# A change to a kernel

A Trainium2 kernel in raw Bass. Each change is traced through the code before it is run; then its result is given, and at the end why.

## The inputs

From the reference program:

~~~python
kernel_name = 'mk_xattn_ffn_d2_seqx_r4_9ff374'
~~~

The reference program's inputs, by name, type and shape:

~~~text
x: float32 [2, 512, 1024]
ctx_4096: float32 [2, 1024, 1024]
mask_BxSxS2_ff0: float32 [2, 512, 1024]
L0_xattn_x1_scale: float32 [1]
L0_xattn_x1_zp: float32 [1]
L0_xattn_x2_scale: float32 [1]
L0_xattn_x2_zp: float32 [1]
L0_ffn_W: float32 [1024, 1024]
L0_ffn_b: float32 [1024]
L0_ffn_A: float32 [8, 16, 1024]
L0_ffn_B: float32 [8, 1024, 16]
L0_ffn_router_W: float32 [8, 1024]
L0_ffn_router_b: float32 [8]
L1_xattn_wq: float32 [1024, 4096]
L1_xattn_wk: float32 [1024, 1024]
L1_xattn_wv: float32 [1024, 1024]
L1_xattn_wo: float32 [4096, 1024]
L1_ffn_W_up: float32 [1024, 1024]
L1_ffn_gate_w: float32 [4, 1024]
L1_ffn_expert_bias: float32 [4]
L1_ffn_lora_A: float32 [4, 8, 1024]
L1_ffn_lora_B: float32 [4, 1024, 8]
~~~

## The kernel

This version passes the check below. Parts that the changes do not touch are left out, as marked.

~~~python
from contextlib import ExitStack
import concourse.bass as bass
from concourse import mybir
F32 = mybir.dt.float32
F32R = mybir.dt.float32r
BF16 = mybir.dt.bfloat16
F16 = mybir.dt.float16
I32 = mybir.dt.int32
ALU = mybir.AluOpType
ACT = mybir.ActivationFunctionType
AX = mybir.AxisListType.X
MAGIC = 12582912.0
EPS = 1e-5
LOWEST = -3.4028234663852886e38
class Signal:
    def __init__(self, nc, ctx, name, order, step=1):
        self.sem = ctx.enter_context(nc.semaphore(name))
        self.step = step
        self.value = {key: (n + 1) * step for n, key in enumerate(order)}
        self.last = len(order) * step
    def __getitem__(self, key):
        return self.value[key]
def fl(ap):
    return ap.rearrange("p a b -> p (a b)")
def f32(ap):
    return ap.bitcast(F32)
def mm3(e, dst, lh, ll, rh, rl, start, stop):
    e.matmul(dst, ll, rh, start=start, stop=False)
    e.matmul(dst, lh, rl, start=False, stop=False)
    return e.matmul(dst, lh, rh, start=False, stop=stop)
def build(nc, A, out):
    with ExitStack() as ctx:
        build_in(nc, ctx, A, out)
RAW = (
# ... lines 35 to 39 left out
RAW_SLOT = {key: int(slot) for key, slot in (one.split(":") for one in RAW.split())}
RAW_ORDER = list(RAW_SLOT)
RAW_BEFORE = {}
# ... lines 43 to 45 left out
SPLIT_ORDER = (
# ... lines 47 to 50 left out
LO_ON_POOL = [f"w{n}" for n in range(4, 32, 2) if n != 18]
LO_ON_DVE = [key for key in SPLIT_ORDER if key not in LO_ON_POOL]
KS = [s for s in range(64) if s // 2 % 2 == 1]
VS = [s for s in range(64) if s // 2 % 2 == 0]
KV_BANKS = [0, 1, 2, 3, 6]
LNS = (
# ... lines 57 to 59 left out
LN_AT = {key: n for n, key in enumerate(LNS)}
TEMP = {("x", i): (0, 1, 2, 0)[i % 4] for i in range(8)}
# ... lines 62 to 66 left out
FFN_BANKS = [[0, 1], [2, 6], [3, 4]] + [[0, 1], [2, 3]] * 2 + [[0, 1]]
W_ORDER = [("q", n) for n in range(8)]
# ... lines 69 to 73 left out
W_AT = {key: n for n, key in enumerate(W_ORDER)}
W_SLOT = [n % 4 if n < 250 else 2 + n % 2 for n in range(len(W_ORDER))]
W_BEFORE = {n: max([m for m in range(n) if W_SLOT[m] == W_SLOT[n]], default=None) for n in range(len(W_ORDER))}
UP_AT = {(62, 2): 0, (62, 3): 1, (63, 0): 2, (63, 1): 3, (63, 2): 4, (63, 3): 5, (64, 0): 6, (64, 1): 7}
UP_LOAD_AT = {(62, 0): 0, (62, 1): 1, (62, 2): 2, (62, 3): 3, (63, 0): 4, (63, 1): 5, (63, 2): 6, (63, 3): 7}
def build_in(nc, ctx, A, out):
    def alloc(stack, name, shape, dt=F32):
        return stack.enter_context(nc.sbuf_tensor(name, shape, dt))
    def signal(name, order, step=1):
        return Signal(nc, ctx, name, list(order), step)
    ps = ctx.enter_context(nc.psum_tensor("ps", [128, 8, 512], F32))
    k_d = nc.dram_tensor("k_scratch", [16, 128, 2, 1024], F32, kind="Internal").ap()
    v_d = nc.dram_tensor("v_scratch", [16, 128, 2, 1024], F16, kind="Internal").ap()
    h_d = nc.dram_tensor("h_scratch", [2, 128, 8, 2, 512], F32, kind="Internal").ap()
    x2_d = nc.dram_tensor("x2_scratch", [8, 128, 1024], F32, kind="Internal").ap()
    x3_d = nc.dram_tensor("x3_scratch", [8, 128, 1024], F32, kind="Internal").ap()
    def bank(b):
        return ps[:, b, :]
    def pair(b):
        return fl(ps[:, b:b + 2, :])
    identf = alloc(ctx, "identf", [128, 128])
    sm = alloc(ctx, "sm", [128, 4, 20])
    scal = alloc(ctx, "scal", [128, 16])
    small = alloc(ctx, "small", [128, 128])
    vsc = alloc(ctx, "vsc", [128, 24])
    one = ExitStack()
    x_lo = alloc(one, "x_lo", [128, 4, 1024])
    raw = alloc(one, "raw", [128, 3, 1024])
    spare = alloc(one, "spare", [128, 2, 1024], F32R)
    x_hi = alloc(one, "x_hi", [128, 4, 1024])
    slots = alloc(one, "slots", [128, 8, 2, 1024], F32R)
    wh = alloc(one, "wh", [128, 2, 1024], F32R)
    wl = alloc(one, "wl", [128, 2, 1024], F32R)
    cosk = alloc(one, "cosk", [128, 1024])
    sink = alloc(one, "sink", [128, 1024])
    u_sb = alloc(one, "u_sb", [128, 2, 512])
    t_sb = alloc(one, "t_sb", [128, 512])
    khl = alloc(one, "khl", [128, 2, 2, 512], F32R)
    ctab = alloc(one, "ctab", [128, 1024])
    tmp = alloc(one, "tmp", [128, 3, 1024])
    kv = ExitStack()
    vhl_sb = alloc(kv, "vhl_sb", [128, 2, 2, 512], F16)
    kv.close()
    ts_sb = alloc(one, "ts_sb", [128, 2, 512], F32R)
    l0 = ExitStack()
# ... lines 119 to 125 left out
    h2h = alloc(h2, "h2h", [128, 8, 512], F32R)
    h2l = alloc(h2, "h2l", [128, 8, 512], F32R)
# ... lines 128 to 186 left out
    def x_tile(i):
        return x_lo[:, i, :] if i < 4 else x_hi[:, i - 4, :]
    def slot(c, hl):
        s = c % 9
        if s == 6:
            return spare[:, hl, :]
        return slots[:, s if s < 6 else s - 1, hl, :]
    def vhl(o, hl):
        return vhl_sb[:, o, hl, :]
    def temp(key):
        t = TEMP[key]
        return cosk[:, :] if t == 3 else tmp[:, t, :]
    def split_dst(key, hl):
        n = int(key[1:])
        if key[0] == "c":
            return slot(n, hl)
        return (wl if hl else wh)[:, n % 2, :]
    def raw_src(key):
        n = int(key[1:])
        if key[0] == "x":
            return A["ctx"][n // 8, n % 8]
        if key[0] == "c":
            return A["ctxT"][n // 8, n % 8] if n < 16 else A["W"][n - 16]
        if n < 32:
            return A["wv" if n % 2 == 0 else "wk"][n % 16 // 2]
        return A["loraA"] if n == 32 else A["loraB"]
    def hT(k, hl):
        return hTa[:, k, hl, :] if k < 4 else hTb[:, k - 4, hl, :]
    def hT_part(w):
        return hTa[:, 2 * w:2 * w + 2, :, :] if w < 2 else hTb[:, 2 * w - 4:2 * w - 2, :, :]
    def w_dst(key, hl):
        if key[0] == "q":
            return (wql if hl else wqh)[:, key[1] % 3, :]
        return (wol if hl else woh)[:, key[1] % 2, key[2], :]
    def w_src(key):
        if key[0] == "q":
            return A["wq"][key[1] // 2 % 32, :, key[1] % 2 * 512:key[1] % 2 * 512 + 512]
        head = (2 * ((key[1] - 2) // 2) + key[2]) % 32
        return A["wo"][head, :, key[1] % 2 * 512:key[1] % 2 * 512 + 512]
    def up(k, hl):
        t, j = [(upa, 0), (upa, 1), (upb, 0), (upc, 0), (upc, 1), (upd, 0), (upe, 0), (upe, 1)][k]
        return t[:, j, hl, :]
    def gate_bank(i):
        return 5 if i < 2 else 7
    def raw3(k):
        return (raw3a, raw3b, raw3c)[k % 3][:, :]
    def has_wo(q):
        return 2 <= q < 66
    def steps():
        for s in range(64):
            if s % 32 == 0:
                yield [0 + s, 1 + s, 2 + s, 3 + s]
            elif s % 32 > 3:
                yield [s]
    def group_order(group):
        if len(group) == 1:
            return [(k, s) for k in range(8) for s in group]
        first, second = group[:2], group[2:]
        out = [(0, s) for s in first]
        for k in range(1, 8):
            out += [(k, s) for s in first] + [(k - 1, s) for s in second]
        return out + [(7, s) for s in second]
    def halves_done(s):
        return [s - 2, s - 1] if s % 4 == 2 else []
    X_NORM_AT = {0: 0, 8: 1, 12: 2, 16: 3, 25: 4, 36: 5, 40: 6, 44: 7}
    X_QUANTISE_AT = {6: 0, 10: 1, 14: 2, 18: 3, 26: 4, 38: 5, 42: 6, 46: 7}
    A_TURN_AT = {9: 0, 14: 1, 18: 2, 22: 3, 29: 4, 41: 5, 45: 6, 50: 7}
    C_LOAD_AT = {4: 1, 6: 2, 8: 3, 10: 4, 12: 5, 14: 6, 16: 7, 20: 8, 24: 9, 38: 11, 40: 12, 42: 13, 44: 14, 46: 15}
    C_QUANTISE_AT = {0: 0, 5: 1, 7: 2, 9: 3, 11: 4, 13: 5, 15: 6, 17: 7, 25: 8, 27: 9, 37: 10, 39: 11, 41: 12, 43: 13,
                     45: 14, 47: 15}
    L0_AT = {24: 0, 53: 1}
    FFN_NORM_AT = {49: 0, 55: 1, 57: 2, 59: 3}
    FFN_TURN_AT = {56: 0, 59: 1}
    BIAS_AT = {56: 0, 57: 1, 60: 2, 61: 3}
# ... lines 261 to 271 left out
    t_htr = signal("t_htr", [("f", 0), ("f", 1), ("f", 2), ("f", 3), ("f", 4), ("h", 0), ("h", 1), ("f", 5), ("h", 2),
                             ("f", 6), ("h", 3), ("f", 7), ("h", 4), ("h", 5), ("h", 6), ("h", 7)])
# ... lines 274 to 299 left out
    v_h2 = signal("v_h2", range(8))
    v_rt = signal("v_rt", [(b, j) for b in range(2) for j in range(8)])
# ... lines 302 to 325 left out
    a_h2 = signal("a_h2", range(8))
# ... lines 327 to 367 left out
    def lo_done(e, key):
        if key[0] == "x":
            e.wait_ge(v_bq.sem, v_bq[key])
        elif key in LO_ON_DVE:
            e.wait_ge(v_lo.sem, v_lo[key])
        else:
            e.wait_ge(p_lo.sem, p_lo[key])
    def weights_split(e):
        e.wait_ge(p_lo.sem, p_lo.last)
        e.wait_ge(v_lo.sem, v_lo.last)
    def sync_program(e):
        def load_raw(key):
            if key in RAW_BEFORE:
                lo_done(e, RAW_BEFORE[key])
            r = RAW_SLOT[key]
            e.dma_start(raw[:, r, :], raw_src(key)).then_inc(d_raw[r].sem, 16)
        def load(name, dst):
            e.dma_start(dst, A[name]).then_inc(d_const[name].sem, 16)
        def store(s):
            o = s % 2
            dst = (k_d if s in KS else v_d)[s // 32 * 8 + s % 32 // 4, :, :, o * 512:o * 512 + 512]
            if s in KS:
                e.wait_ge(p_klo.sem, p_klo[s])
                e.dma_start(dst, f32(khl[:, o, :, :])).then_inc(d_khl[o].sem, 16)
            else:
                e.wait_ge(v_klo.sem, v_klo[s])
                e.dma_start(dst, vhl_sb[:, o, :, :]).then_inc(d_vhl[o].sem, 16)
        for key in ("w0", "c0", "c1", "w1", "c2", "c3", "c4", "c5", "c6", "c7"):
# ... lines 396 to 459 left out
        def store_x2(i):
            e.wait_ge(v_x2.sem, v_x2[i, 1])
            e.dma_start(x2_d[i], x_tile(i)).then_inc(d_x[i].sem, 16)
        def store_h(tile):
            b, i = tile // 4, tile % 4
            for j in range(2):
                e.wait_ge(v_klo.sem, v_klo[tile, j])
                for hl in range(2):
                    e.dma_start(h_d[b, :, 4 * j:4 * j + 4, hl, i * 128:i * 128 + 128],
                                f32(khl[:, j, hl, :]).rearrange("p (k t) -> p k t", k=4)).then_inc(d_khl[j].sem, 16)
        def load_w(key):
            n = W_AT[key]
            if W_BEFORE[n] is not None:
                e.wait_ge(p_wlo.sem, p_wlo[W_BEFORE[n]])
            e.dma_start(araw[:, W_SLOT[n], :], w_src(key)).then_inc(d_ar[W_SLOT[n]].sem, 16)
        def load_h(b, w):
            e.wait_ge(d_khl[w // 2].sem, d_khl[w // 2][4 * b + 3, 1])
            e.dma_start(f32(hT_part(w)), h_d[b, :, 2 * w:2 * w + 2, :, :]).then_inc(d_h[w].sem, 16)
        def load_k(G):
            if G < 16:
                if G > 1:
                    e.wait_ge(t_s.sem, t_s[16 * (G - 2) + 15])
                e.dma_start(f32(ksb[:, G % 2, :, :]), k_d[G]).then_inc(d_k[G % 2].sem, 16)
        def load_v(G):
            if G < 16:
                if G > 0:
                    e.wait_ge(t_av.sem, t_av[4 * (G - 1) + 3])
                e.dma_start_transpose(vsb[:, :, :], v_d[G].rearrange("p a b -> p (a b)")).then_inc(d_v.sem, 16)
        def turn_p(n):
            H, i = n // 4, n % 4
            e.wait_ge(v_pl.sem, v_pl[n])
            if H > 1:
                e.wait_ge(t_av.sem, t_av[H - 2])
            e.dma_start_transpose(pT[:, H % 2, :, i * 128:i * 128 + 128], pp[:, n % 3, :]).then_inc(d_pt[i].sem, 16)
        def load_mask(b, i):
            e.dma_start(mask[:, i, :], A["mask"][b * 4 + i]).then_inc(d_m[i].sem, 16)
        def load_x3(i):
            e.wait_ge(d_xs[i % 4].sem, d_xs[i % 4][i // 4])
            if i >= 3:
                e.wait_ge(v_y.sem, v_y[i - 3, 1])
            e.dma_start(x3[:, i % 3, :], x3_d[i]).then_inc(d_x3[i % 3].sem, 16)
        def load_up(k):
            if k > 2:
                e.wait_ge(p_up.sem, p_up[k - 3])
            elif k == 0:
                e.wait_ge(p_wlo.sem, p_wlo[W_AT["o", 62, 1]])
            elif k == 1:
                e.wait_ge(p_qlo.sem, p_qlo.last)
            else:
                e.wait_ge(v_qr.sem, v_qr.last)
            e.dma_start(raw3(k), A["up"][k]).then_inc(d_r3[k % 3].sem, 16)
# ... lines 511 to 556 left out
        for o in range(2):
            e.wait_ge(d_khl[o].sem, d_khl[o].last)
            e.wait_ge(d_vhl[o].sem, d_vhl[o].last)
        e.wait_ge(t_htr.sem, t_htr.last)
        load_v(0)
        turn_p(0)
# ... lines 563 to 618 left out
    def tensor_program(e):
# ... lines 620 to 640 left out
        def a_turn(tile):
            e.wait_ge(a_rs.sem, a_rs[tile])
            if tile == 0:
                e.wait_ge(d_const["identb"].sem, 16)
            else:
                e.wait_ge(a_a1T.sem, a_a1T[tile - 1])
            if tile == 4:
                e.wait_ge(v_l0.sem, v_l0[0, 6, 0])
            pb = bank(7).bitcast(BF16)
            for k in range(8):
                m = e.transpose(pb[:, k * 128:k * 128 + 128], a_sb[:, tile % 2, k * 128:k * 128 + 128], identb[:, :])
            m.then_inc(t_atr.sem, 1)
        def l0_product(b):
# ... lines 654 to 663 left out
            for n in range(8):
# ... lines 665 to 672 left out
                m.then_inc(t_l0.sem, 1)
        def turn_tile(key, bk):
            e.wait_ge(v_h.sem, v_h[key])
            for j in range(8):
                m = e.transpose(ps[:, bk + j // 4, j % 4 * 128:j % 4 * 128 + 128], temp(key)[:, j * 128:j * 128 + 128],
                                identf[:, :])
            m.then_inc(t_htr.sem, 1)
        def ffn_turn(tile):
            if 0 < tile < 4 or tile > 4:
                e.wait_ge(v_h2.sem, v_h2[tile - 1])
            elif tile == 0:
                e.wait_ge(d_const["identf"].sem, 16)
                e.wait_ge(v_l0.sem, v_l0[1, 7, 0])
            else:
                e.wait_ge(v_x2.sem, v_x2[1, 1])
                e.wait_ge(v_ts.sem, v_ts[0])
            turn_tile(("f", tile), 4 if tile < 4 else 6)
        def h_turn(tile):
            if tile:
                e.wait_ge(v_klo.sem, v_klo[tile - 1, 1])
            else:
                e.wait_ge(v_x2.sem, v_x2[2, 1])
            turn_tile(("h", tile), 4)
        def router_end(b):
            e.wait_ge(v_rt.sem, v_rt[b, 2])
            if b == 0:
                e.wait_ge(d_const["rw"].sem, 16)
                e.wait_ge(d_const["rb"].sem, 16)
                e.wait_ge(a_a1T.sem, a_a1T[7])
            else:
                e.wait_ge(v_h2.sem, v_h2[7])
            for k in range(8):
                m = e.matmul(ps[:, 7 - b, 0:8], temp(("r", b))[:, k * 128:k * 128 + 128], small[:, 64 + k * 8:72 + k * 8],
                             start=k == 0, stop=k == 7)
            m.then_inc(t_rt.sem, 1)
# ... lines 708 to 716 left out
        def lora_t(b):
            if b == 0:
                e.wait_ge(a_hi.sem, a_hi["w32"])
                e.wait_ge(v_lo.sem, v_lo["w32"])
                e.wait_ge(v_l0.sem, v_l0[1, 6, 0])
                e.wait_ge(v_rt.sem, v_rt[0, 3])
            e.wait_ge(v_h2.sem, v_h2[4 * b + 3])
            for k in range(8):
                m = mm3(e, bank(7), wh[:, 0, k * 128:k * 128 + 128], wl[:, 0, k * 128:k * 128 + 128], h2h[:, k, :],
                        h2l[:, k, :], k == 0, k == 7)
            m.then_inc(t_lt.sem, 1)
        def ffn_main(tile, k, nh, bk):
            i = tile % 4
            m = mm3(e, bank(bk), h2h[:, k, i * 128:i * 128 + 128], h2l[:, k, i * 128:i * 128 + 128],
                    slot(16 + k, 0)[:, nh * 512:nh * 512 + 512], slot(16 + k, 1)[:, nh * 512:nh * 512 + 512], k == 0, False)
            if k == 7:
                m.then_inc(t_fm.sem, 1)
        def ffn_half(tile, nh):
            if (tile, nh) == (2, 0):
                e.wait_ge(v_kr.sem, v_kr[63])
            elif (tile, nh) == (2, 1):
                e.wait_ge(v_h2.sem, v_h2[3])
            else:
                e.wait_ge(v_x2.sem, v_x2[{(3, 0): (0, 0), (3, 1): (0, 1), (4, 0): (1, 0), (4, 1): (2, 0)}.get(
                    (tile, nh), (tile - 2, nh))])
            e.wait_ge(v_h2.sem, v_h2[tile])
            for k in range(8):
                ffn_main(tile, k, nh, FFN_BANKS[tile][nh])
        def ffn_end(tile):
            b, i = tile // 4, tile % 4
            if i == 0:
                e.wait_ge(v_tl.sem, v_tl[b])
            if tile == 0:
                e.wait_ge(a_hi.sem, a_hi["w33"])
                e.wait_ge(v_lo.sem, v_lo["w33"])
            for nh in range(2):
                mm3(e, bank(FFN_BANKS[tile][nh]), ts_sb[:, 0, i * 128:i * 128 + 128], ts_sb[:, 1, i * 128:i * 128 + 128],
                    wh[:, 1, nh * 512:nh * 512 + 512], wl[:, 1, nh * 512:nh * 512 + 512], False, True
                    ).then_inc(t_fl.sem, 1)
        e.wait_ge(v_h2.sem, v_h2[1])
        e.wait_ge(v_klo.sem, v_klo[61])
        for k in range(9):
            if k < 8:
                e.wait_ge(a_hi.sem, a_hi[f"c{16 + k}"])
                lo_done(e, f"c{16 + k}")
            if k == 1:
                e.wait_ge(v_kr.sem, v_kr[62])
            if k in (2, 6):
                ffn_turn(2 + k // 6)
            for i in range(2):
                for nh in range(2):
                    if 0 <= k - i < 8:
                        ffn_main(i, k - i, nh, FFN_BANKS[i][nh])
        router_end(0)
        ffn_half(2, 0)
        lora_t(0)
        ffn_half(2, 1)
        ffn_end(0)
        ffn_end(1)
        ffn_end(2)
        ffn_half(3, 0)
        ffn_half(3, 1)
        ffn_turn(4)
        h_turn(0)
        ffn_end(3)
        ffn_half(4, 0)
        h_turn(1)
        ffn_turn(5)
        ffn_half(4, 1)
        h_turn(2)
        ffn_turn(6)
        ffn_half(5, 0)
        h_turn(3)
        ffn_turn(7)
        lora_t(1)
        router_end(1)
        ffn_half(5, 1)
        ffn_end(4)
        ffn_end(5)
        ffn_half(6, 0)
        h_turn(4)
        ffn_half(6, 1)
        ffn_end(6)
        h_turn(5)
        ffn_half(7, 0)
        ffn_half(7, 1)
        h_turn(6)
        ffn_end(7)
        def q_part(H, w, bk=5):
            if w % 2 == 0:
                n = W_AT["q", 2 * H + w // 2]
                e.wait_ge(p_wlo.sem, p_wlo[n])
            if H % 32 == 0 or H == 1 or (H == 33 and w == 0):
                e.wait_ge(d_h[w].sem, d_h[w][H // 32])
            if w == 0 and H > 2:
                e.wait_ge(v_qr.sem, v_qr[H - 1])
            elif w == 0 and H == 2:
                e.wait_ge(v_klo.sem, v_klo[7, 1])
            for k in (2 * w, 2 * w + 1):
                sl = (2 * H + k // 4) % 3
                c = k % 4 * 128
                m = mm3(e, bank(bk), wqh[:, sl, c:c + 128], wql[:, sl, c:c + 128], hT(k, 0), hT(k, 1), k == 0, k == 7)
            m.then_inc(t_q.sem, 1)
        def scores(n):
# ... lines 821 to 865 left out
        def turn3(i):
            sl = i % 2
            e.wait_ge(v_h4.sem, v_h4[i])
            if i == 0:
                e.wait_ge(v_max.sem, v_max.last)
            else:
                e.wait_ge(v_h4l.sem, v_h4l[i - 1])
            for j in range(8):
                m = e.transpose(ps[:, 2 + j // 4, j % 4 * 128:j % 4 * 128 + 128], h4[:, sl, j * 128:j * 128 + 128],
                                identf[:, :])
            m.then_inc(t_h4.sem, 1)
        def gate(i):
# ... lines 878 to 891 left out
            m.then_inc(t_g.sem, 1)
        def main3(i, k, nh, bk):
            sl = i % 2
            if i == 0 and nh == 0:
# ... lines 896 to 909 left out
        for w in (0, 1):
            if w == 0:
                e.wait_ge(v_h2.sem, v_h2[7])
            q_part(0, w, 7)
        e.wait_ge(v_rt.sem, v_rt[1, 3])
        for w in (0, 1):
            q_part(1, w, 6)
# ... lines 917 to 971 left out
    def vector_program(e):
        def tt(dst, a, b, op):
            return e.tensor_tensor(dst, a, b, op)
        def split_lo(key):
            e.wait_ge(a_hi.sem, a_hi[key])
            tt(split_dst(key, 1), raw[:, RAW_SLOT[key], :], f32(split_dst(key, 0)), ALU.subtract).then_inc(v_lo.sem, 1)
        def rope(src, cos, sin, u, t):
            tt(u, src, cos, ALU.mult)
            tt(t[0:64], src[64:128], sin[64:128], ALU.mult)
            return tt(t[64:128], src[0:64], sin[0:64], ALU.mult)
        def layernorm(key, x, dst):
            n = LN_AT[key]
            c = sm[:, n % 4, :]
            e.bn_stats(c[:, 0:6], x[:, 0:512])
            e.bn_stats(c[:, 6:12], x[:, 512:1024]).then_inc(v_ln.sem, 1)
            e.wait_ge(v_ln.sem, v_ln[n, 0])
            e.bn_aggr(c[:, 12:14], c[:, 0:12]).then_inc(v_ln.sem, 1)
            e.wait_ge(v_ln.sem, v_ln[n, 1])
            e.tensor_scalar(c[:, 14:15], c[:, 13:14], EPS, None, ALU.add).then_inc(v_ln.sem, 1)
            e.wait_ge(a_sqrt.sem, a_sqrt[n])
            e.reciprocal(c[:, 16:17], c[:, 15:16]).then_inc(v_ln.sem, 1)
            e.wait_ge(v_ln.sem, v_ln[n, 3])
            e.tensor_scalar(c[:, 17:18], c[:, 16:17], c[:, 16:17], c[:, 14:15], ALU.mult, ALU.mult).then_inc(v_ln.sem, 1)
            e.wait_ge(v_ln.sem, v_ln[n, 4])
            e.tensor_scalar(c[:, 18:19], c[:, 17:18], -0.5, 1.5, ALU.mult, ALU.add).then_inc(v_ln.sem, 1)
            e.wait_ge(v_ln.sem, v_ln[n, 5])
            e.tensor_scalar(c[:, 19:20], c[:, 18:19], c[:, 16:17], None, ALU.mult).then_inc(v_ln.sem, 1)
            e.wait_ge(v_ln.sem, v_ln[n, 6])
            return e.tensor_scalar(dst, x, c[:, 12:13], c[:, 19:20], ALU.subtract, ALU.mult)
        def quantise(key, q, src, rs, z, dst):
            e.tensor_scalar(q, src, scal[:, rs:rs + 1], scal[:, z:z + 1], ALU.mult, ALU.add).then_inc(v_q.sem, 1)
            e.wait_ge(v_q.sem, v_q[key, 0])
            e.tensor_scalar(q, q, MAGIC, MAGIC, ALU.add, ALU.max).then_inc(v_q.sem, 1)
            e.wait_ge(v_q.sem, v_q[key, 1])
            return e.tensor_scalar(dst, q, MAGIC + 255.0, -(MAGIC + 128.0), ALU.min, ALU.add)
        R = small[:, 0:8]
# ... lines 1008 to 1020 left out
        def v_scale(s):
            G, o = s // 4, s % 2
            c = vsc[:, 16:24]
            e.reduce_max(c[:, o:o + 1], bank(KV_BANKS[s % 5]), AX, apply_absolute_value=True).then_inc(v_sc.sem, 1)
            if o == 0:
                return
# ... lines 1027 to 1036 left out
        def v_end(s):
            e.wait_ge(a_vh.sem, a_vh[s])
            e.scalar_tensor_tensor(out=vhl(s % 2, 1), in0=bank(KV_BANKS[s % 5]), scalar=vsc[:, 21:22], in1=vhl(s % 2, 0),
                                   op0=ALU.mult, op1=ALU.subtract).then_inc(v_klo.sem, 1)
        def x_norm(tile):
            e.wait_ge(d_x[tile].sem, d_x[tile]["load"])
            layernorm(("x", tile), x_tile(tile), temp(("x", tile))).then_inc(v_h.sem, 1)
        def x_quantise(tile):
            h = temp(("x", tile))
            e.wait_ge(v_h.sem, v_h["x", tile])
            if tile > 1:
                e.wait_ge(t_atr.sem, t_atr[tile - 2])
            quantise(("a", tile), h, h, 4, 1, a_sb[:, tile % 2, :]).then_inc(v_a.sem, 1)
        def c_quantise(n):
            key = f"x{n}"
            r = RAW_SLOT[key]
            e.wait_ge(d_raw[r].sem, d_raw[r][key])
            if n == 8:
                e.wait_ge(t_l0.sem, t_l0[0, 7])
            quantise(("x", n), raw[:, r, :], raw[:, r, :], 5, 3, bq[:, n % 8, :]).then_inc(v_bq.sem, 1)
        def l0_end(b):
            rows = R[:, 4 * b:4 * b + 4]
            e.wait_ge(a_rs.sem, a_rs[4 * b + 3])
            e.tensor_scalar(rows, rows, scal[:, 7:8], None, ALU.mult).then_inc(v_rows.sem, 1)
            for nh in range(2):
                e.wait_ge(t_l0.sem, t_l0[b, "c", nh])
                e.tensor_scalar(ctab[:, nh * 512:nh * 512 + 512], bank(4 + nh), scal[:, 6:7], scal[:, 9:10], ALU.mult,
                                ALU.add).then_inc(v_ctab.sem, 1)
            for n in range(8):
                i, nh = n // 2, n % 2
# ... lines 1067 to 1071 left out
                    e.wait_ge(v_rows.sem, v_rows[b])
                    e.wait_ge(v_ctab.sem, v_ctab[b, 1])
                e.scalar_tensor_tensor(out=q, in0=bank(L0_BANKS[n % 3]), scalar=R[:, tile:tile + 1],
                                       in1=ctab[:, nh * 512:nh * 512 + 512], op0=ALU.add, op1=ALU.add).then_inc(v_l0.sem, 1)
                e.wait_ge(v_l0.sem, v_l0[b, n, 0])
                e.scalar_tensor_tensor(out=xs, in0=q, scalar=scal[:, 8:9], in1=xs, op0=ALU.mult,
                                       op1=ALU.add).then_inc(v_l0.sem, 1)
        def ffn_norm(tile):
            before = {3: ("f", 0), 4: ("f", 2), 5: ("f", 3), 6: ("h", 0), 7: ("h", 2)}.get(tile)
            if before:
                if before == ("f", 2):
                    e.wait_ge(t_htr.sem, t_htr["f", 2])
                elif before == ("h", 2):
                    e.wait_ge(t_htr.sem, t_htr["f", 5])
                else:
                    e.wait_ge(t_htr.sem, t_htr[before])
            if tile in (0, 4):
                e.wait_ge(v_l0.sem, v_l0[tile // 4, 7, 1])
            layernorm(("f", tile), x_tile(tile), temp(("f", tile))).then_inc(v_h.sem, 1)
        def ffn_lo(tile):
            bk, i = 4 if tile < 4 else 6, tile % 4
            e.wait_ge(a_h2.sem, a_h2[tile])
            tt(h2l[:, :, i * 128:i * 128 + 128], pair(bk).rearrange("p (k t) -> p k t", k=8),
               f32(h2h[:, :, i * 128:i * 128 + 128]), ALU.subtract).then_inc(v_h2.sem, 1)
        def router(b):
            e.wait_ge(v_h2.sem, v_h2[4 * b + 3])
            e.tensor_reduce(small[:, 8:16], f32(h2h[:, :, 179:511]), AX, ALU.add)
            e.tensor_reduce(small[:, 16:24], f32(h2l[:, :, 179:511]), AX, ALU.add).then_inc(v_rt.sem, 1)
            e.wait_ge(v_rt.sem, v_rt[b, 0])
            tt(small[:, 8:16], small[:, 8:16], small[:, 16:24], ALU.add).then_inc(v_rt.sem, 1)
            e.wait_ge(v_rt.sem, v_rt[b, 1])
            if b == 1:
                e.wait_ge(t_htr.sem, t_htr["h", 2])
            else:
                e.wait_ge(t_htr.sem, t_htr["f", 1])
            e.tensor_copy(temp(("r", b)).rearrange("p (k m) -> p k m", k=8),
                          small[:, 8:16].unsqueeze(2).broadcast_to([128, 8, 128])).then_inc(v_rt.sem, 1)
        def router_end(b):
            e.wait_ge(t_rt.sem, t_rt[b])
            e.scalar_tensor_tensor(out=small[:, 16:24], in0=ps[:, 7 - b, 0:8], scalar=1.0 / 332.0, in1=small[:, 40:48],
                                   op0=ALU.mult, op1=ALU.add).then_inc(v_rt.sem, 1)
            e.wait_ge(v_rt.sem, v_rt[b, 3])
            e.reduce_max(small[:, 32:33], small[:, 16:24], AX).then_inc(v_rt.sem, 1)
            e.wait_ge(v_rt.sem, v_rt[b, 4])
            e.tensor_scalar(small[:, 33:34], small[:, 32:33], -1.0, None, ALU.mult).then_inc(v_rt.sem, 1)
            e.wait_ge(a_rt.sem, a_rt[b])
            e.reciprocal(small[:, 35:36], small[:, 34:35])
            e.tensor_tensor_reduce(out=small[:, 56:64], in0=small[:, 24:32], in1=small[:, 48:56], scale=2.0, scalar=0.0,
                                   op0=ALU.mult, op1=ALU.add, accum_out=small[:, 36:37]).then_inc(v_rt.sem, 1)
            e.wait_ge(v_rt.sem, v_rt[b, 6])
            e.tensor_scalar(small[:, 37 + b:38 + b], small[:, 36:37], small[:, 35:36], None, ALU.mult).then_inc(v_rt.sem, 1)
        def lora_scale(b):
            e.wait_ge(t_lt.sem, t_lt[b])
            e.wait_ge(v_rt.sem, v_rt[b, 7])
            if b == 0:
                e.wait_ge(p_klo.sem, p_klo[62])
            e.tensor_scalar(u_sb[:, 0, :], bank(7), small[:, 37 + b:38 + b], None, ALU.mult).then_inc(v_ts.sem, 1)
            e.wait_ge(a_ts.sem, a_ts[b])
            tt(ts_sb[:, 1, :], u_sb[:, 0, :], f32(ts_sb[:, 0, :]), ALU.subtract).then_inc(v_tl.sem, 1)
        def ffn_end(tile):
            x = x_tile(tile)
            for nh in range(2):
                xs = x[:, nh * 512:nh * 512 + 512]
                e.wait_ge(t_fl.sem, t_fl[tile, nh])
                if nh == 0:
                    e.wait_ge(p_xb.sem, p_xb[tile])
                tt(xs, bank(FFN_BANKS[tile][nh]), xs, ALU.add).then_inc(v_x2.sem, 1)
            before = {0: ("r", 0), 2: ("f", 4), 3: ("h", 1), 4: ("f", 6), 5: ("h", 3), 6: ("f", 7), 7: ("r", 1)}.get(tile)
            if before == ("r", 0):
                e.wait_ge(t_rt.sem, t_rt[0])
            elif before == ("r", 1):
                e.wait_ge(t_rt.sem, t_rt[1])
            elif before:
                e.wait_ge(t_htr.sem, t_htr[before])
            if tile == 6:
                e.wait_ge(t_htr.sem, t_htr["f", 7])
            e.wait_ge(v_x2.sem, v_x2[tile, 1])
            layernorm(("h", tile), x, temp(("h", tile))).then_inc(v_h.sem, 1)
        def h_lo(tile):
            for j in range(2):
                e.wait_ge(a_khi.sem, a_khi[tile, j])
                tt(khl[:, j, 1, :], bank(4 + j), f32(khl[:, j, 0, :]), ALU.subtract).then_inc(v_klo.sem, 1)
        for key in SPLIT_ORDER[:10]:
            split_lo(key)
# ... lines 1156 to 1159 left out
        e.reciprocal(scal[:, 5:6], scal[:, 2:3])
        tt(scal[:, 8:9], scal[:, 0:1], scal[:, 2:3], ALU.mult).then_inc(v_scal.sem, 1)
        e.wait_ge(v_scal.sem, v_scal[0])
        e.tensor_scalar(scal[:, 9:10], scal[:, 6:7], scal[:, 7:8], 1024.0, ALU.mult, ALU.mult).then_inc(v_scal.sem, 1)
        e.wait_ge(v_scal.sem, v_scal[1])
        for group in steps():
# ... lines 1166 to 1190 left out
            elif s == 62:
                kv_end(s)
                split_lo("c17")
                split_lo("c18")
            else:
                kv_end(s)
                if s % 4 == 3 and s < 62 or s == 61:
                    split_lo(f"w{s // 2 + 2}")
                if s == 29:
                    split_lo("c8")
                if s == 59:
                    split_lo("c16")
            if s in X_NORM_AT:
                x_norm(X_NORM_AT[s])
            if s in C_QUANTISE_AT:
                c_quantise(C_QUANTISE_AT[s])
            if s in X_QUANTISE_AT:
                x_quantise(X_QUANTISE_AT[s])
            if s - 1 in FFN_TURN_AT:
                ffn_lo(FFN_TURN_AT[s - 1])
            if s in FFN_NORM_AT:
                ffn_norm(FFN_NORM_AT[s])
        for key in ("c19", "w33", "c20"):
            split_lo(key)
        ffn_lo(2)
        split_lo("c21")
        split_lo("c22")
        ffn_lo(3)
        split_lo("c23")
        router(0)
        ffn_norm(4)
        router_end(0)
        ffn_norm(5)
        lora_scale(0)
        ffn_end(0)
        ffn_end(1)
        ffn_end(2)
        ffn_lo(4)
        h_lo(0)
        ffn_norm(6)
        ffn_end(3)
        h_lo(1)
        ffn_lo(5)
        h_lo(2)
        ffn_lo(6)
        ffn_norm(7)
        h_lo(3)
        ffn_lo(7)
        router(1)
        router_end(1)
        lora_scale(1)
        ffn_end(4)
        h_lo(4)
        ffn_end(5)
        h_lo(5)
        ffn_end(6)
        h_lo(6)
        ffn_end(7)
        h_lo(7)
        def q_end(H, bk=5):
            e.wait_ge(t_q.sem, t_q[H, 3])
            if H == 0:
                e.wait_ge(d_const["cosq"].sem, 16)
                e.wait_ge(d_const["sinq"].sem, 16)
                e.wait_ge(t_fl.sem, t_fl.last)
            else:
                e.wait_ge(p_qlo.sem, p_qlo[H - 1])
            rope(bank(bk), cosq[:, :], sinq[:, :], ua[:, :], ta[:, :]).then_inc(v_qr.sem, 1)
        def scores_max(n):
            H, i = n // 4, n % 4
            c = st[:, H % 4, :]
            e.wait_ge(t_s.sem, t_s[n])
            if H % 32 == 0:
                e.wait_ge(d_m[i].sem, d_m[i][H // 32])
            e.tensor_tensor_reduce(out=psb[:, n % 3, :], in0=pair(n % 2 * 2), in1=mask[:, i, :], scale=1.0, scalar=LOWEST,
                                   op0=ALU.add, op1=ALU.max, accum_out=c[:, i:i + 1]).then_inc(v_max.sem, 1)
            e.wait_ge(v_max.sem, v_max[n])
            e.tensor_scalar(c[:, 4 + i:5 + i], c[:, i:i + 1], -1.0, None, ALU.mult).then_inc(v_nmax.sem, 1)
        def row_scale(n):
            i = n % 4
            c = st[:, n // 4 % 4, :]
            e.wait_ge(a_exp.sem, a_exp[n])
            e.reciprocal(c[:, 12 + i:13 + i], c[:, 8 + i:9 + i]).then_inc(v_rs.sem, 1)
            e.wait_ge(v_rs.sem, v_rs[n, 0])
            e.tensor_scalar(c[:, 16 + i:17 + i], c[:, 12 + i:13 + i], 32768.0, None, ALU.mult).then_inc(v_rs.sem, 1)
        def p_lo(n):
            i, r = n % 4, n % 3
            e.wait_ge(a_ph.sem, a_ph[n])
            e.scalar_tensor_tensor(out=pp[:, r, 1024:2048], in0=psb[:, r, :], scalar=st[:, n // 4 % 4, 16 + i:17 + i],
                                   in1=pp[:, r, 0:1024], op0=ALU.mult, op1=ALU.subtract).then_inc(v_pl.sem, 1)
        def o_lo(H):
            e.wait_ge(a_o.sem, a_o[H])
            e.scalar_tensor_tensor(out=osb[:, H % 3, 1, :], in0=bank(4), scalar=vsc[:, H // 4:H // 4 + 1],
                                   in1=f32(osb[:, H % 3, 0, :]), op0=ALU.mult, op1=ALU.subtract).then_inc(v_olo.sem, 1)
        def wo_add(q, i):
            if not has_wo(q):
                return
            nh = q % 2
            xs = xa[:, i, nh * 512:nh * 512 + 512]
            e.wait_ge(t_wo.sem, t_wo[q, i])
            if (q - 2) % 32 == 0:
                e.wait_ge(d_xa[i].sem, d_xa[i][(q - 2) // 32])
            tt(xs, bank(6 + i % 2), xs, ALU.add).then_inc(v_xa.sem, 1)
        def norm3(i):
            e.wait_ge(d_x3[i % 3].sem, d_x3[i % 3][i])
            if i > 1:
                e.wait_ge(t_h4.sem, t_h4[i - 2])
            layernorm(("y", i), x3[:, i % 3, :], h4[:, i % 2, :]).then_inc(v_h4.sem, 1)
        def h4_lo(i):
            e.wait_ge(a_h4.sem, a_h4[i])
            tt(h4l[:, i % 2, :, :], pair(2).rearrange("p (k t) -> p k t", k=8), f32(h4h[:, i % 2, :, :]),
               ALU.subtract).then_inc(v_h4l.sem, 1)
        def gate(i):
            g = g_sb[:, i % 2, :]
            e.wait_ge(a_g.sem, a_g[i])
            tt(g[:, 32:68], ps[:, gate_bank(i), 0:36], g[:, 68:104], ALU.add).then_inc(v_g.sem, 1)
            if i == 0:
                e.wait_ge(d_const["eb"].sem, 16)
                e.wait_ge(v_zz.sem, v_zz["zs"])
            e.wait_ge(v_g.sem, v_g[i, 0])
            tt(g[:, 0:4], g[:, 64:68], eb[:, 0:4], ALU.add).then_inc(v_g.sem, 1)
            e.wait_ge(v_g.sem, v_g[i, 1])
            e.reduce_max(g[:, 4:5], g[:, 0:4], AX).then_inc(v_g.sem, 1)
            e.wait_ge(v_g.sem, v_g[i, 2])
            e.tensor_scalar(g[:, 8:12], g[:, 0:4], g[:, 4:5], None, ALU.is_equal).then_inc(v_g.sem, 1)
            e.wait_ge(v_g.sem, v_g[i, 3])
            e.tensor_tensor_scan(g[:, 12:16], eb[:, 4:8], g[:, 8:12], 0.0, ALU.mult, ALU.add).then_inc(v_g.sem, 1)
            e.wait_ge(v_g.sem, v_g[i, 4])
            e.scalar_tensor_tensor(out=g[:, 16:20], in0=g[:, 12:16], scalar=1.0, in1=g[:, 8:12], op0=ALU.is_equal,
# ... lines 1320 to 1367 left out
        for i in range(8):
# ... lines 1369 to 1373 left out
            e.wait_ge(a_z.sem, a_z[i])
            tt(ztl[:, sl, :], ps[:, 6, 0:128], f32(zth[:, sl, :]), ALU.subtract).then_inc(v_zl.sem, 1)
            if 1 <= i < 7:
                gate(i + 1)
            for nh in range(2):
# ... lines 1379 to 1381 left out
                tt(y[:, sl, nh * 512:nh * 512 + 512], bank(bks[nh]), x3[:, i % 3, nh * 512:nh * 512 + 512],
                   ALU.add).then_inc(v_y.sem, 1)
    def scalar_program(e):
        def split_hi(key):
            n, r = int(key[1:]), RAW_SLOT[key]
            e.wait_ge(d_raw[r].sem, d_raw[r][key])
            if key[0] == "w" and n > 1:
                e.wait_ge(t_kv.sem, t_kv[2 * (n - 2) + 1])
            if key[0] == "c" and n > 8:
                e.wait_ge(t_kv.sem, t_kv[(31, n - 9) if n < 16 else 31 if n == 16 else (63, n - 17)])
            e.copy(split_dst(key, 0), raw[:, r, :]).then_inc(a_hi.sem, 1)
        def kv_end(s):
# ... lines 1394 to 1399 left out
            elif o == 1:
                e.wait_ge(v_sc.sem, v_sc[s // 4, 6])
                for r in (s - 1, s):
                    if r > 3:
                        e.wait_ge(d_vhl[r % 2].sem, d_vhl[r % 2][r - 4])
                    e.activation(vhl(r % 2, 0), bank(KV_BANKS[r % 5]), ACT.Copy, scale=vsc[:, 21:22]).then_inc(a_vh.sem, 1)
        def root(key):
            n = LN_AT[key]
            c = sm[:, n % 4, :]
            e.wait_ge(v_ln.sem, v_ln[n, 2])
            e.activation(c[:, 15:16], c[:, 14:15], ACT.Sqrt).then_inc(a_sqrt.sem, 1)
        def row_sum(tile):
            av = a_sb[:, tile % 2, :]
            e.wait_ge(v_a.sem, v_a[tile])
            e.activation(av, av, ACT.Copy, accum_out=small[:, tile:tile + 1]).then_inc(a_rs.sem, 1)
        def a_end(tile):
            i = tile % 4
            e.wait_ge(t_atr.sem, t_atr[tile])
            if tile == 4:
                e.wait_ge(t_l0.sem, t_l0[0, 7])
            e.copy(a1T[:, :, i * 128:i * 128 + 128],
                   bank(7).bitcast(BF16).rearrange("p (k t) -> p k t", k=8)).then_inc(a_a1T.sem, 1)
        def ffn_hi(tile):
            bk, i = 4 if tile < 4 else 6, tile % 4
            e.wait_ge(t_htr.sem, t_htr["f", tile])
            if tile == 0:
                e.wait_ge(t_l0.sem, t_l0.last)
            elif tile > 3:
                e.wait_ge(t_fm.sem, t_fm[tile - 4, 1])
            e.copy(h2h[:, :, i * 128:i * 128 + 128], pair(bk).rearrange("p (k t) -> p k t", k=8)).then_inc(a_h2.sem, 1)
        def router_exp(b):
            e.wait_ge(v_rt.sem, v_rt[b, 5])
            e.activation(small[:, 24:32], small[:, 16:24], ACT.Exp, bias=small[:, 33:34],
                         accum_out=small[:, 34:35]).then_inc(a_rt.sem, 1)
        def lora_hi(b):
            e.wait_ge(v_ts.sem, v_ts[b])
            if b:
                e.wait_ge(t_fl.sem, t_fl[3, 1])
            else:
                for o in range(2):
                    e.wait_ge(d_vhl[o].sem, d_vhl[o].last)
            e.copy(ts_sb[:, 0, :], u_sb[:, 0, :]).then_inc(a_ts.sem, 1)
        def h_hi(tile):
            e.wait_ge(t_htr.sem, t_htr["h", tile])
            for j in range(2):
                e.wait_ge(d_khl[j].sem, d_khl[j][(tile - 1, 1) if tile else 62 + j])
                e.copy(khl[:, j, 0, :], bank(4 + j)).then_inc(a_khi.sem, 1)
        for key in SPLIT_ORDER[:10]:
# ... lines 1448 to 1493 left out
        router_exp(0)
        root(("f", 5))
        lora_hi(0)
        def split_w(key):
            n = W_AT[key]
            e.wait_ge(d_ar[W_SLOT[n]].sem, d_ar[W_SLOT[n]][n])
            if key[0] == "q":
                if key[1] == 0:
                    weights_split(e)
                if key[1] > 2:
                    m = key[1] - 3
                    e.wait_ge(t_q.sem, t_q[m // 2, 1 if m % 2 == 0 else 3])
            elif key[1] > 3:
                e.wait_ge(t_wo.sem, t_wo[key[1] - 2, 3])
            e.copy(w_dst(key, 0), araw[:, W_SLOT[n], :]).then_inc(a_whi.sem, 1)
        root(("h", 0))
        root(("h", 1))
        root(("h", 2))
        ffn_hi(4)
        h_hi(0)
        root(("f", 6))
        root(("h", 3))
        h_hi(1)
        ffn_hi(5)
        h_hi(2)
        ffn_hi(6)
        root(("f", 7))
        h_hi(3)
        ffn_hi(7)
        router_exp(1)
        lora_hi(1)
        root(("h", 4))
        split_w(("q", 0))
        h_hi(4)
        root(("h", 5))
        split_w(("q", 1))
        h_hi(5)
        root(("h", 6))
        split_w(("q", 2))
        h_hi(6)
        root(("h", 7))
        split_w(("q", 3))
        h_hi(7)
        def q_hi(H):
            e.wait_ge(p_qu.sem, p_qu[H])
            if H > 1:
                e.wait_ge(t_s.sem, t_s[4 * H - 5])
            e.copy(qsb[:, H % 2, 0, :], ua[:, :]).then_inc(a_qhi.sem, 1)
        def exp(n):
            H, i = n // 4, n % 4
            P = psb[:, n % 3, :]
            c = st[:, H % 4, :]
            e.wait_ge(v_nmax.sem, v_nmax[n])
            e.activation(P, P, ACT.Exp, bias=c[:, 4 + i:5 + i], accum_out=c[:, 8 + i:9 + i]).then_inc(a_exp.sem, 1)
        def p_hi(n):
            i, r = n % 4, n % 3
            e.wait_ge(v_rs.sem, v_rs[n, 1])
            if n > 2:
                e.wait_ge(d_pt[(n - 3) % 4].sem, d_pt[(n - 3) % 4][(n - 3) // 4])
            e.activation(pp[:, r, 0:1024], psb[:, r, :], ACT.Copy, scale=st[:, n // 4 % 4, 16 + i:17 + i]).then_inc(a_ph.sem, 1)
        def o_hi(H):
            e.wait_ge(t_av.sem, t_av[H])
            if H > 2:
                q = H if H % 2 else H - 1
                e.wait_ge(t_wo.sem, t_wo[q, 3])
            e.activation(osb[:, H % 3, 0, :], bank(4), ACT.Copy, scale=vsc[:, H // 4:H // 4 + 1]).then_inc(a_o.sem, 1)
        def h4_hi(i):
            e.wait_ge(t_h4.sem, t_h4[i])
            if i == 0:
                e.wait_ge(p_up.sem, p_up[5])
            if i > 1:
                e.wait_ge(t_l3.sem, t_l3[i - 2, 1])
            e.copy(h4h[:, i % 2, :, :], pair(2).rearrange("p (k t) -> p k t", k=8)).then_inc(a_h4.sem, 1)
        def gate_copy(i):
            e.wait_ge(t_g.sem, t_g[i])
            if i > 1:
                e.wait_ge(v_z.sem, v_z[i - 2])
            e.copy(g_sb[:, i % 2, 68:104], ps[:, gate_bank(i), 36:72]).then_inc(a_g.sem, 1)
# ... lines 1572 to 1632 left out
    def gpsimd_program(e):
        def split_lo(key):
            e.wait_ge(a_hi.sem, a_hi[key])
            e.tensor_tensor(split_dst(key, 1), raw[:, RAW_SLOT[key], :], f32(split_dst(key, 0)),
                            ALU.subtract).then_inc(p_lo.sem, 1)
        def kv_end(s):
            if s not in KS:
                return
            u = u_sb[:, s % 2, :]
            e.wait_ge(v_kr.sem, v_kr[s])
            e.tensor_tensor(u, u, t_sb[:, :], ALU.add).then_inc(p_ku.sem, 1)
            e.wait_ge(a_khi.sem, a_khi[s])
            e.tensor_tensor(khl[:, s % 2, 1, :], u, f32(khl[:, s % 2, 0, :]), ALU.subtract).then_inc(p_klo.sem, 1)
        def bias(tile):
            x = x_tile(tile)
            e.wait_ge(v_h.sem, v_h["f", tile])
            if tile == 0:
                e.wait_ge(d_const["bias"].sem, 16)
            e.tensor_tensor(x, x, ctab[:, :], ALU.add).then_inc(p_xb.sem, 1)
        for group in steps():
            for s in group:
# ... lines 1654 to 1660 left out
        def split_w(key):
            n = W_AT[key]
            e.wait_ge(a_whi.sem, a_whi[n])
            e.tensor_tensor(w_dst(key, 1), araw[:, W_SLOT[n], :], f32(w_dst(key, 0)), ALU.subtract).then_inc(p_wlo.sem, 1)
        def q_lo(H):
            e.wait_ge(v_qr.sem, v_qr[H])
            e.tensor_tensor(ua[:, :], ua[:, :], ta[:, :], ALU.add).then_inc(p_qu.sem, 1)
            e.wait_ge(a_qhi.sem, a_qhi[H])
            e.tensor_tensor(qsb[:, H % 2, 1, :], ua[:, :], f32(qsb[:, H % 2, 0, :]), ALU.subtract).then_inc(p_qlo.sem, 1)
# ... lines 1670 to 1701 left out
def kernel(**inp):
# ... lines 1703 to 1706 left out
    def c(a):
        return np.ascontiguousarray(a)
    f = {k: np.asarray(v) for k, v in inp.items()}
    ctx = f["ctx_4096"]
    def slices(w, n):
        return c(w.reshape(8, 128, n, 128).transpose(2, 1, 0, 3).reshape(n, 128, 1024))
    def rows(w, m):
        return c(w.reshape(8, 128, m).transpose(1, 0, 2).reshape(128, 8 * m))
    inv = (np.float32(1.0) / (np.float64(10000.0) ** (np.arange(0, 128, 2, dtype=np.float32) / np.float32(128)))
# ... lines 1716 to 1718 left out
    root = float(np.sqrt(np.float32(128.0)))
# ... lines 1720 to 1727 left out
    rb = np.concatenate([np.tile(f["L0_ffn_router_b"][None, :], (128, 1)), onehot], 1)
    eb = np.concatenate([np.tile(f["L1_ffn_expert_bias"][None, :], (128, 1)), np.ones((128, 4), np.float32)], 1)
    arrays = {
# ... lines 1731 to 1737 left out
        "scal": np.tile(scal[None, :], (128, 1)),
# ... lines 1739 to 1742 left out
        "bias": np.tile(f["L0_ffn_b"][None, :], (128, 1)),
# ... lines 1744 to 1753 left out
    aps = {k[3:]: nc.dram_tensor(k, v.shape, mybir.dt.from_np(v.dtype), kind="ExternalInput").ap()
           for k, v in arrays.items()}
    o = nc.dram_tensor("out_0", (8, 128, 1024), F32, kind="ExternalOutput").ap()
# ... lines 1757 to 1760 left out
~~~

## The check

Each version is built for the chip and then run in the instruction-level simulator with its race detector on. The run must end, and the outputs must be finite and agree with the reference within bounds. A version can fail by a data race, a semaphore race, a deadlock, NaN or inf, wrong values, a read of memory that it has not written, or a refusal by the build. The simulator fills memory that was never written with NaN and refuses most reads of bytes that still belong to an earlier tile.

## Change 1, to the kernel above

~~~diff
--- before.py
+++ after.py
@@ -94,7 +94,7 @@
     identf = alloc(ctx, "identf", [128, 128])
     sm = alloc(ctx, "sm", [128, 4, 20])
     scal = alloc(ctx, "scal", [128, 16])
-    small = alloc(ctx, "small", [128, 128])
+    small = alloc(ctx, "small", [128, 176])
     vsc = alloc(ctx, "vsc", [128, 24])
     one = ExitStack()
     x_lo = alloc(one, "x_lo", [128, 4, 1024])
@@ -767,33 +767,33 @@
                 for nh in range(2):
                     if 0 <= k - i < 8:
                         ffn_main(i, k - i, nh, FFN_BANKS[i][nh])
+        ffn_half(2, 0)
         router_end(0)
-        ffn_half(2, 0)
         lora_t(0)
         ffn_half(2, 1)
         ffn_end(0)
         ffn_end(1)
         ffn_end(2)
         ffn_half(3, 0)
+        ffn_turn(4)
         ffn_half(3, 1)
-        ffn_turn(4)
         h_turn(0)
-        ffn_end(3)
         ffn_half(4, 0)
         h_turn(1)
         ffn_turn(5)
+        ffn_end(3)
+        h_turn(2)
         ffn_half(4, 1)
-        h_turn(2)
         ffn_turn(6)
+        h_turn(3)
         ffn_half(5, 0)
-        h_turn(3)
         ffn_turn(7)
+        ffn_half(5, 1)
+        router_end(1)
         lora_t(1)
-        router_end(1)
-        ffn_half(5, 1)
         ffn_end(4)
+        ffn_half(6, 0)
         ffn_end(5)
-        ffn_half(6, 0)
         h_turn(4)
         ffn_half(6, 1)
         ffn_end(6)
@@ -1093,12 +1093,22 @@
             e.wait_ge(a_h2.sem, a_h2[tile])
             tt(h2l[:, :, i * 128:i * 128 + 128], pair(bk).rearrange("p (k t) -> p k t", k=8),
                f32(h2h[:, :, i * 128:i * 128 + 128]), ALU.subtract).then_inc(v_h2.sem, 1)
+        def row_sums(tile):
+            i = tile % 4
+            rows = slice(i * 128 + (51 if i == 1 else 0), i * 128 + (127 if i == 3 else 128))
+            c = small[:, 112 + 16 * i:128 + 16 * i]
+            e.wait_ge(v_h2.sem, v_h2[tile])
+            if tile == 5:
+                e.wait_ge(v_rt.sem, v_rt[0, 1])
+            e.tensor_reduce(c[:, 0:8], f32(h2h[:, :, rows]), AX, ALU.add)
+            m = e.tensor_reduce(c[:, 8:16], f32(h2l[:, :, rows]), AX, ALU.add)
+            if i == 3:
+                m.then_inc(v_rt.sem, 1)
         def router(b):
-            e.wait_ge(v_h2.sem, v_h2[4 * b + 3])
-            e.tensor_reduce(small[:, 8:16], f32(h2h[:, :, 179:511]), AX, ALU.add)
-            e.tensor_reduce(small[:, 16:24], f32(h2l[:, :, 179:511]), AX, ALU.add).then_inc(v_rt.sem, 1)
+            row_sums(4 * b + 3)
             e.wait_ge(v_rt.sem, v_rt[b, 0])
-            tt(small[:, 8:16], small[:, 8:16], small[:, 16:24], ALU.add).then_inc(v_rt.sem, 1)
+            e.tensor_reduce(small[:, 8:16], small[:, 128:176].rearrange("p (j k) -> p k j", j=6), AX,
+                            ALU.add).then_inc(v_rt.sem, 1)
             e.wait_ge(v_rt.sem, v_rt[b, 1])
             if b == 1:
                 e.wait_ge(t_htr.sem, t_htr["h", 2])
@@ -1210,13 +1220,16 @@
                 ffn_lo(FFN_TURN_AT[s - 1])
             if s in FFN_NORM_AT:
                 ffn_norm(FFN_NORM_AT[s])
-        for key in ("c19", "w33", "c20"):
-            split_lo(key)
+        split_lo("c19")
+        row_sums(1)
+        split_lo("w33")
+        split_lo("c20")
         ffn_lo(2)
         split_lo("c21")
         split_lo("c22")
         ffn_lo(3)
         split_lo("c23")
+        row_sums(2)
         router(0)
         ffn_norm(4)
         router_end(0)
@@ -1228,24 +1241,26 @@
         ffn_lo(4)
         h_lo(0)
         ffn_norm(6)
+        h_lo(1)
         ffn_end(3)
-        h_lo(1)
         ffn_lo(5)
         h_lo(2)
+        row_sums(5)
+        ffn_norm(7)
         ffn_lo(6)
-        ffn_norm(7)
         h_lo(3)
+        row_sums(6)
         ffn_lo(7)
         router(1)
         router_end(1)
         lora_scale(1)
         ffn_end(4)
+        ffn_end(5)
         h_lo(4)
-        ffn_end(5)
+        ffn_end(6)
         h_lo(5)
-        ffn_end(6)
+        ffn_end(7)
         h_lo(6)
-        ffn_end(7)
         h_lo(7)
         def q_end(H, bk=5):
             e.wait_ge(t_q.sem, t_q[H, 3])
@@ -1512,12 +1527,12 @@
         ffn_hi(4)
         h_hi(0)
         root(("f", 6))
+        h_hi(1)
         root(("h", 3))
-        h_hi(1)
         ffn_hi(5)
         h_hi(2)
+        root(("f", 7))
         ffn_hi(6)
-        root(("f", 7))
         h_hi(3)
         ffn_hi(7)
         router_exp(1)
~~~

### Trace

1. The hunks in order.
 - `small` grows from 128 to 176 fp32 columns (192 bytes more per partition).
 - Tensor queue: `ffn_half(2, 0)` moves ahead of `router_end(0)`. `ffn_turn(4)` moves ahead of `ffn_half(3, 1)`. `ffn_end(3)` moves behind `ffn_turn(5)`. `h_turn(2)`, `h_turn(3)`, `ffn_half(5, 1)`, `router_end(1)`, `lora_t(1)` and `ffn_half(6, 0)` also move (banks 0 to 7; t_htr, t_fm, t_fl, t_rt, t_lt).
 - Vector: new `row_sums(tile)` writes `small[:, 128:176]`; `router` calls it and folds six blocks; v_rt.
 - Vector order: `row_sums` 1, 2, 5, 6 added; `h_lo(1)` before `ffn_end(3)`; `ffn_norm(7)` before `ffn_lo(6)`; tail `ffn_end`/`h_lo` interleave changed.
 - Scalar: `h_hi(1)` before `root(("h", 3))`; `root(("f", 7))` before `ffn_hi(6)`.

2. Space. Printed tensors at the peak: x_lo 16, raw 12, spare 8, x_hi 16, slots 64, wh 8, wl 8, cosk 4, sink 4, u_sb 4, t_sb 2, khl 8, ctab 4, tmp 12, ts_sb 4 = 174 KiB. h2h and h2l add 32, giving 206 KiB = 210944 bytes. The head tensors are 512 + 320 + 64 + 512 + 96 = 1504. Sum 212448, with the change 212640. The Trainium skill's SBUF page gives about 208 KiB usable, about 212,800, so only about 200 bytes remain. The l0 tensors and later overlays are left out; on the printed tensors the growth fits.

3. Are the six blocks the right columns? `c = small[:, 112 + 16 * i:128 + 16 * i]` gives 128:144, 144:160, 160:176 for i = 1, 2, 3. Rows are 128+51=179 to 256, 256 to 384, 384 to 511. The union is 179:511, the old range. `"p (j k) -> p k j"` with j=6 splits 48 columns into three high and three low blocks and yields [128, 8, 6], reduced to [128, 8]. Tile 0 and 4 are never summed, as before. Only fp32 rounding order differs.

4. Are those bytes written and visible before the fold? Vector order for b=0 is `row_sums(1)`, `row_sums(2)`, then `row_sums(3)` inside `router(0)`, whose second reduce does `m.then_inc(v_rt.sem, 1)`. The fold follows `e.wait_ge(v_rt.sem, v_rt[b, 0])`. The PSUM page states that VectorE's queue is strict FIFO, and the increment fires on the last of the six reduces, so all six are covered. For b=1 `row_sums(5)`, `(6)`, `(7)` do the same.

5. Does `row_sums(5)` overwrite blocks still being read by fold 0? It waits `v_rt[0, 1]`, which that fold increments; tiles 6 and 7 come later in the same queue. Increments per b: last reduce, fold, copy, then five in `router_end`: eight, matching `range(8)`. `row_sums` adds none for i other than 3.

6. Reads of h2: `row_sums(1)` waits `v_h2[1]`, from `ffn_lo(1)` at s=60, earlier in the queue; that `ffn_lo` itself waited `a_h2[1]`. The later overwrite by `ffn_hi(5)` waits `t_htr["f", 5]`, whose turn follows `v_x2[1, 1]`, a vector event well after `row_sums(1)` to `(3)` and the v_rt waits. Tiles 5 and 6 are read after their own `v_h2`, and `router(1)` ends them through v_rt.

7. Signal orders. t_htr is listed f0..f4, h0, h1, f5, h2, f6, h3, f7, h4.. The new tensor queue turns f4, h0, h1, f5, h2, f6, h3, f7, h4, h5, h6: the same. ffn halves remain (2,0),(2,1),...,(7,1); ends 0..7; layernorms f4, f5, h0, h1, h2, f6, h3, f7, h4..h7 unchanged; roots in the same order; `h_lo` and `h_hi` still ascend. No wait value changes its meaning.

8. Banks. `ffn_half(2, 0)` writes bank 3 after `v_kr[63]` (63 % 5 = 3, bank 3) and needs nothing from the router. `ffn_turn(4)` on 6 and 7 waits `v_x2[1, 1]` (bank 6) and `v_ts[0]` (bank 7). `h_turn(0)` on 4 and 5 waits `v_x2[2, 1]`. With tile 3 open in banks 0 and 1, `ffn_half(4, 0)` starts bank 2 after `v_x2[1, 0]`; turns between touch 4 to 7. So no start flag clears tile 3's bits before `ffn_end(3)`. `ffn_half(5, 0)` waits `v_x2[3, 0]`; `ffn_half(6, 0)` waits `v_x2[4, 0]`, and tile 5 sits open in 0 and 1. `router_end(1)` (bank 6) and `lora_t(1)` (bank 7) both wait `v_h2[7]`.

9. Deadlock in the middle? Vector: `ffn_end(2)` needs f4's turn, which needs only `v_x2[1, 1]`, `v_ts[0]` and `v_h["f", 4]`. `ffn_lo(4)`, `h_lo(0)`, `ffn_norm(6)` (h0 turned) follow; scalar gives `ffn_hi(4)`, `h_hi(0)`, root f6, `h_hi(1)`. Tensor `ffn_half(4, 0)` gets `v_h2[4]`, then h1 gets `v_klo[0, 1]`; f5 and `ffn_end(3)` follow. Vector `h_lo(1)` completes, then `ffn_end(3)`, whose root h3 is next on scalar. `ffn_lo(5)`, `h_lo(2)`, `row_sums(5)`, `ffn_norm(7)`, `ffn_lo(6)` match scalar `ffn_hi(5)`, `h_hi(2)`, root f7, `ffn_hi(6)`. h2 is turned after `v_klo[1, 1]`, f6 after `v_h2[5]`, h3 after `v_klo[2, 1]`, and f7 after `v_h2[6]`. Nothing circular.

10. `ffn_norm(7)` waits `t_htr["f", 5]` although the key reads `("h", 2)`. Could it overwrite h2's temp? The TEMP lines are left out. The move is harmless in any case: `h_lo(2)` already stands before it and waits `a_khi[2]`, which follows `t_htr["h", 2]`.

11. Tail, where scalar is unchanged. Vector `ffn_end(5)` now precedes `h_lo(4)`. Its root h5 stands behind `h_hi(4)`, which needs only h4's turn (after `v_klo[3, 1]` and `v_h["h", 4]`) and the earlier store, not `h_lo(4)`. `ffn_end(6)` needs root h6, behind `h_hi(5)`, needing h5's turn and tile 4's store; both need `h_lo(4)`, which precedes. `ffn_end(7)` needs t_fl of tile 7, behind h6's turn, which waits `v_klo[5, 1]`; `h_lo(5)` precedes. Root h7 needs `h_hi(6)` and tile 5's store. That chain ends too.

12. Router and lora 1: vector waits t_rt then t_lt; the new tensor order supplies them so. `lora_hi(1)` waits `t_fl[3, 1]`, long issued. The sync order of `store_x2` and `store_h` is left out; `h_lo(1)` before `v_x2[3]` requires store_h(0) not to queue behind store_x2(3), which printed lines do not settle.

13. Forecast: the riskiest new access is the fold of `small[:, 128:176]` over reduces without their own increments, closed by `v_rt[b, 0]` on the last reduce and by `v_rt[0, 1]` for reuse. The reorders keep signal order, banks and progress on the printed lines. What remains is the hidden sync order and hidden space, so a pass is expected.

Verdict before the run: it passes the check (chance of passing: 86 in 100).

### Result

The version passed the check.

## Why change 1 passed

A near version failed with a data race:

~~~text
PsumBankConflict: PSUM bank conflict (core 0): DVE READ(ps) and the earlier Activation READ(ps) both use PSUM bank 4, partitions 0-31, and nothing orders them: the earlier instruction is Activation instruction #139 and engine DVE is only synchronized with Activation instructions through #138.
Prior Instruction I-18269 : ACT TensorCopy wait:S[t_htr]>=2 out=[dt.float32r@h2h_set+128:[[4096, 128], [512, 8], [1, 128]]] in=[dt.float32@ps_set+2048:[[4096, 128], [1, 1024]]]  update:S[a_h2]++1
[cut]
~~~

From that version to this one (the hunks that bear on the fault; 4 others are left out):

~~~diff
--- before.py
+++ after.py
@@ -1091,18 +1091,23 @@
         def ffn_lo(tile):
             bk, i = 4 if tile < 4 else 6, tile % 4
-            h = pair(bk).rearrange("p (k t) -> p k t", k=8)
-            if i:
-                e.wait_ge(t_htr.sem, t_htr["f", tile])
-                if tile == 5:
-                    e.wait_ge(v_rt.sem, v_rt[0, 7])
-                e.tensor_reduce(small[:, 8 * i - 8:8 * i], h[:, :, 51 if i == 1 else 0:127 if i == 3 else 128], AX, ALU.add)
             e.wait_ge(a_h2.sem, a_h2[tile])
-            tt(h2l[:, :, i * 128:i * 128 + 128], h,
+            tt(h2l[:, :, i * 128:i * 128 + 128], pair(bk).rearrange("p (k t) -> p k t", k=8),
                f32(h2h[:, :, i * 128:i * 128 + 128]), ALU.subtract).then_inc(v_h2.sem, 1)
+        def row_sums(tile):
+            i = tile % 4
+            rows = slice(i * 128 + (51 if i == 1 else 0), i * 128 + (127 if i == 3 else 128))
+            c = small[:, 112 + 16 * i:128 + 16 * i]
+            e.wait_ge(v_h2.sem, v_h2[tile])
+            if tile == 5:
+                e.wait_ge(v_rt.sem, v_rt[0, 1])
+            e.tensor_reduce(c[:, 0:8], f32(h2h[:, :, rows]), AX, ALU.add)
+            m = e.tensor_reduce(c[:, 8:16], f32(h2l[:, :, rows]), AX, ALU.add)
+            if i == 3:
+                m.then_inc(v_rt.sem, 1)
         def router(b):
-            e.wait_ge(v_h2.sem, v_h2[4 * b + 3])
-            tt(small[:, 8:16], small[:, 0:8], small[:, 8:16], ALU.add).then_inc(v_rt.sem, 1)
+            row_sums(4 * b + 3)
             e.wait_ge(v_rt.sem, v_rt[b, 0])
-            tt(small[:, 8:16], small[:, 8:16], small[:, 16:24], ALU.add).then_inc(v_rt.sem, 1)
+            e.tensor_reduce(small[:, 8:16], small[:, 128:176].rearrange("p (j k) -> p k j", j=6), AX,
+                            ALU.add).then_inc(v_rt.sem, 1)
             e.wait_ge(v_rt.sem, v_rt[b, 1])
             if b == 1:
~~~

The easiest place to break was the summing of each tile's transposed rows. `row_sums` first runs `e.wait_ge(v_h2.sem, v_h2[tile])` and then reduces `h2h` and `h2l`, both SBUF tensors, so it adds no PSUM read. In the passing `ffn_lo`, the only PSUM read stands behind `e.wait_ge(a_h2.sem, a_h2[tile])`, that is, after the Scalar copy out of the same banks.

The near version shows what this prevents. Its `ffn_lo` ran `e.tensor_reduce(...)` on `pair(bk)` after waiting, for tile 1, only `t_htr["f", tile]`, ahead of the `a_h2` wait. The message's earlier instruction is the Scalar copy waiting `S[t_htr]>=2` and updating `a_h2`; its source `ps_set+2048` starts at bank 4, and its destination `h2h_set+128` fits `ffn_hi(1)`. DVE was ordered only through Activation #138, while that copy is #139. The DVE instruction is not printed; it is likely the reduce of tile 1.

The deciding rule is in the message and also in the Trainium skill's PSUM page: two engines on one bank and quadrant must be ordered, reads against reads included.

The fold in `router` is kept right by `v_rt[b, 0]` on the last reduce, and reuse by `v_rt[0, 1]`.

The trace in hindsight. The forecast was right. Step 6 decided it, by placing the `row_sums` reads of tiles 1, 5 and 6 behind their own `v_h2` (the same wait in `row_sums` covers tiles 2, 3 and 7); steps 4 and 5 closed the fold and the reuse of `small`. The trace did not say outright that these reads avoid PSUM, which is the fault the near version shows. Step 4 infers completion of the earlier reduces from the queue's order. Steps 2 and 12 left doubts on hidden lines: the small remaining space, and the sync order of `store_h(0)` against `store_x2(3)`. The pass settles both for the build and the simulator. The chip was not run.

To carry over. When a reduction is added on data that another engine is evacuating from PSUM, check that the two engines' reads of the bank are ordered against each other, not only behind the matmul or transpose (the reduction waits for that engine's read, or that engine waits for the reduction), or that the reduction reads the SBUF copies after their semaphore.
